# A change to a kernel

A Trainium2 kernel in raw Bass. Each change is traced through the code before it is run; then its result is given, and at the end why.

## The inputs

From the reference program:

~~~python
kernel_name = 'mk_seq_postln_d2_jaxref_r8_59ee39'
~~~

The reference program's inputs, by name, type and shape:

~~~text
L0_attn_x: float32 [16, 256, 256]
L0_attn_W_in: float32 [256, 1312]
L0_attn_A_log: float32 [64]
L0_attn_dt_bias: float32 [64]
L0_attn_B_norm_bias: float32 [1, 64]
L0_attn_C_norm_bias: float32 [1, 64]
L0_attn_W_out: float32 [512, 256]
L0_ffn_wq_gate: int32 [704, 256]
L0_ffn_s_gate: float32 [704]
L0_ffn_wq_up: int32 [704, 256]
L0_ffn_s_up: float32 [704]
L0_ffn_wq_down: int32 [256, 704]
L0_ffn_s_down: float32 [256]
L1_attn_w_qkv: float32 [768, 256]
L1_attn_w_swiglu: float32 [2048, 256]
L1_attn_w_out: float32 [256, 1024]
L1_ffn_W_up: float32 [16, 448, 256]
L1_ffn_W_gate: float32 [16, 448, 256]
L1_ffn_W_down: float32 [16, 256, 448]
L1_ffn_gate_inp: float32 [16, 256]
~~~

## The kernel

This version passes the check below. Parts that the changes do not touch are left out, as marked.

~~~python
from contextlib import ExitStack
import numpy as np
import concourse.bass as bass
from concourse import mybir
F32 = mybir.dt.float32
BF16 = mybir.dt.bfloat16
I32 = mybir.dt.int32
U32 = mybir.dt.uint32
ALU = mybir.AluOpType
ACT = mybir.ActivationFunctionType
AX_X = mybir.AxisListType.X
P = 128
T = 256
NT = T // P
D = 256
DC = D // P
DI = 512
H = 64
HD = DI // H
N = 64
REST = 2 * N + 2 * H + N // 2
LV = 7
# ... lines 23 to 26 left out
NE = 16
TOPK = 4
# ... lines 29 to 39 left out
DVE_A, DVE_B = 20, 16
SUFFIX, PREFIX, STRICT, ONES, SHIFT, EDGE, IDENT = range(LV, LV + 7)
MASK0 = LV + 7
def constant_matrices():
    r, c = np.arange(P)[:, None], np.arange(P)[None, :]
    m = np.zeros((P, MASK0 + LV, P), np.float32)
    for k in range(LV):
# ... lines 47 to 50 left out
        m[:, MASK0 + k] = same & ~right_r & right_c
    m[:, SUFFIX] = r > c
    m[:, PREFIX] = r <= c
    m[:, STRICT] = r < c
    m[:, ONES] = 1
    m[:, SHIFT] = r == c + 1
# ... lines 57 to 59 left out
def tile_count(tokens):
    most = (tokens * TOPK + NE * (P - 1) + NE - 1) // P
    return -(-most // UN) * UN
class Signal:
    def __init__(self, sem, per):
        self.sem, self.per = sem, per
    def at(self, s, k=None):
        return s * self.per + (self.per if k is None else k)
# ... lines 68 to 73 left out
        self.eng, self.sem = eng, sem
# ... lines 75 to 77 left out
    def __init__(self, eng, sem, per):
        self.eng, self.sem, self.per, self.k, self.s = eng, sem, per, 0, 0
    def start(self, s):
        self.s, self.k = s, 0
    def go_on(self, s):
        self.s = s
    def step(self, ins):
        self.k += 1
        ins.then_inc(self.sem, 1)
        self.eng.wait_ge(self.sem, self.s * self.per + self.k)
    def end(self):
        assert self.k == self.per, (self.k, self.per)
def spread(ap, axis, n):
    a = ap.unsqueeze(axis)
    shape = list(a.shape)
# ... lines 93 to 100 stand in the diff
    def one_round(i):
        for name in ORDER:
            s = i + SHIFT_OF[name[0]]
            whole, _, k = name.partition(".")
            if whole in pieces and (not isinstance(i, int) or 0 <= s < nseq):
                pieces[whole](s, *([int(k)] if k else []))
    first, end = 3, max(3, nseq - 1)
    for i in range(-1, first):
        one_round(i)
    if end > first:
        with eng.Fori(first, end) as i:
            one_round(i)
    for i in range(end, nseq + 3):
        one_round(i)
def build(nc, ins, out):
    nseq = ins["x"].shape[0] // T
    ntok = nseq * T
# ... lines 118 to 123 left out
    with ExitStack() as whole:
# ... lines 125 to 127 left out
        layers_block(nc, ins, nseq, cap, ident, small, base, meta_dram, x3_dram)
        experts_block(nc, ins, ntok, cap, ntile, ident, small, base, meta_dram, x3_dram, yk_dram)
        combine_block(nc, nseq, x3_dram, yk_dram, out)
SM_P, SM_E, SM_DST, SM_TRI, SM_I = 0, 1, 1 + NE, 1 + NE + NT * TOPK, 1 + NE + NT * TOPK + NE * NE
def small_constants(ntile):
# ... lines 133 to 138 left out
    s[:, SM_TRI:SM_I] = np.tril(np.ones((NE, NE))).reshape(1, -1)
    s[:, SM_I:] = np.arange(ntile)
    return s
def layers_block(nc, ins, nseq, cap, ident, small, base, meta_dram, x3_dram):
    with ExitStack() as ctx:
        def sb(name, shape, dt=F32):
            return ctx.enter_context(nc.sbuf_tensor(name, shape, dt))
        def sig(name, per):
            return Signal(ctx.enter_context(nc.semaphore(name)), per)
        const = sb("const", [P, MASK0 + LV, P])
# ... lines 149 to 159 left out
        dt_bias = sb("dt_bias", [P, H])
        neg_a = sb("neg_a", [P, H])
        bc_bias = sb("bc_bias", [P, 2, N])
# ... lines 163 to 167 left out
        vl = sb("vl", [P, NT, 2 * H])
        eu = sb("eu", [P, NT, 2 * H])
        rec = sb("rec", [P, NT, 2 * H])
        lnw = sb("lnw", [P, NT, H])
        dt = sb("dt", [P, NT, H])
        d_a = sb("d_a", [P, NT, H])
        ld = sb("ld", [P, NT, H])
        q = sb("q", [P, NT, H])
        g = sb("g", [P, NT, H])
        coef = sb("coef", [P, NT, H])
        dtm = sb("dtm", [P, NT])
        power = sb("power", [P, 4])
        dth = sb("dth", [P, NT, N // 2])
        bcn = sb("bcn", [P, NT, 2, N])
        bct = sb("bct", [P, NT, 2, N])
        bcu = sb("bcu", [P, NT, 2, N])
        bcr = sb("bcr", [P, NT, 2, N])
        ssq = sb("ssq", [P, NT, 2])
        ang = sb("ang", [P, NT, 2, N // 2])
        turns = sb("turns", [P, NT, 2, N // 2])
        cs = sb("cs", [P, NT, 2, N // 2])
        cb = sb("cb", [P, NT])
        bcT = sb("bcT", [N, NT, 2, P])
        decay = sb("decay", [P, LV + 1, NT, H])
        masked = sb("masked", [P, NT, LV, P])
        cb_all = sb("cb_all", [P, NT + 1, P])
# ... lines 194 to 211 left out
        x2n = sb("x2n", [P, NT, D])
        sq_b = sb("sq_b", [P, D])
        scales = sb("scales", [P, 2 * NT])
        qk_ss = sb("qk_ss", [P, NT, 2])
        eq = sb("eq", [P, NT, D])
        wv = sb("wv", [P, NT, 2, D])
        den = sb("den", [P, NT, D])
        yc = sb("yc", [P, NT, D])
        x3 = sb("x3", [P, NT, D])
        x3T = sb("x3T", [P, DC, T])
        logits = sb("logits", [P, NT, NE])
        top = sb("top", [P, NT, 8])
        topi = sb("topi", [P, NT, 8], U32)
        topf = sb("topf", [P, NT, TOPK])
        ez = sb("ez", [P, NT, TOPK])
# ... lines 227 to 233 stand in the diff
        dst = sb("dst", [P, NT, TOPK])
        tok = sb("tok", [P, NT])
        meta = sb("meta", [P, NT, TOPK, 4], U32)
        padding = sb("padding", [P, cap // P, 4], U32)
        pa = ctx.enter_context(nc.psum_tensor("pa", [P, 4, 512], F32))
        pb = ctx.enter_context(nc.psum_tensor("pb", [P, 4, 512], F32))
        ident = ident[:, :]
        def mat(k):
            return const[:, k, :]
        loads = [(const[:, :, :], ins["matrices"]), (ident, ins["matrices"][:, IDENT, :]), (small[:, :], ins["small"]),
                 (w_in[:, :, :], ins["w_in"].rearrange("(c p) n -> p c n", p=P)),
                 (dt_bias[:, :], ins["dt_bias"]), (neg_a[:, :], ins["a_log"]),
                 (bc_bias[:, :, :], ins["bc_bias"]),
                 (w_out[:, :, :], ins["w_out"].rearrange("(c p) n -> p c n", p=P))]
        loads_b = [(w_gate[:, :, :].bitcast(I32), ins["w_gate"].rearrange("(c p) n -> p c n", p=P)),
# ... lines 249 to 288 left out
        masked_ready = sig("masked_ready", 2 * NT)
        cb_copied = sig("cb_copied", 1)
        xg_ready = sig("xg_ready", 1)
        u_ready = sig("u_ready", LV + 1)
        level_done = sig("level_done", LV + 1)
        v_scaled = sig("v_scaled", LV + 1)
        y_added = sig("y_added", LV + 2)
# ... lines 296 to 307 left out
        dve_a = sig("dve_a", DVE_A)
        x1_transposed = sig("x1_transposed", 1)
        x1T_ready = sig("x1T_ready", 1)
        ffn_projected = sig("ffn_projected", FJ)
        ffn_silu = sig("ffn_silu", FJ)
        ffn_h = sig("ffn_h", FJ)
        ffn_out = sig("ffn_out", 1)
        x2_ready = sig("x2_ready", NT)
        x2n_ready = sig("x2n_ready", NT)
        x2_transposed = sig("x2_transposed", 1)
        x2T_ready = sig("x2T_ready", 1)
        qk_projected = sig("qk_projected", NT)
        v_projected = sig("v_projected", 1)
        qk_ss_ready = sig("qk_ss_ready", NT * 2)
        qk_rms_ready = sig("qk_rms_ready", 1)
# ... lines 323 to 329 stand in the diff
        sw_projected = sig("sw_projected", SJ)
        sw_silu = sig("sw_silu", SJ)
        sw_h = sig("sw_h", SJ)
        sw_out = sig("sw_out", NT)
        x3_ready = sig("x3_ready", NT)
        x3_transposed = sig("x3_transposed", 1)
        x3T_ready = sig("x3T_ready", 1)
        logits_done = sig("logits_done", 1)
        logits_copied = sig("logits_copied", 1)
        gap_ready = sig("gap_ready", 1)
        top_exp = sig("top_exp", 1)
        chosen_ready = sig("chosen_ready", 1)
        counted = sig("counted", 1)
        meta_ready = sig("meta_ready", 1)
        x3_stored = sig("x3_stored", 16)
        meta_stored = sig("meta_stored", 16 * NT * TOPK)
        dve_b = sig("dve_b", DVE_B)
        block = ctx.enter_context(nc.Block())
        @block.sync
        def _(sp):
# ... lines 350 to 372 left out
            run_skewed(sp, nseq, {"N0": load_x, "F1": load_rows, "C7": store_x3})
            sp.wait_ge(x3_stored.sem, x3_stored.at(nseq - 1))
        @block.tensor
        def _(pe):
            mm = nc.tensor.matmul
            pe_carrier = Carrier(pe, pe_waited)
            def project(s, first, width, bank, done):
                for t in range(NT):
                    for c in range(DC):
                        last = mm(pa[:, bank + t, 0:width], xT[:, c, t * P:(t + 1) * P],
                                  w_in[:, c, first:first + width], start=c == 0, stop=c == DC - 1)
                    last.then_inc(done.sem, 1)
            def f1(s):
                if isinstance(s, int) and s == 0:
                    pe.wait_ge(setup_loaded.sem, setup_loaded.at(0))
                pe.wait_ge(xT_in.sem, xT_in.at(s))
                if later(s):
                    pe.wait_ge(ynT_ready.sem, ynT_ready.before(s))
                project(s, 2 * DI, REST, 0, rest_projected)
            def f2(s):
                if later(s):
                    pe.wait_ge(norm1[0].sem, norm1[0].before(s))
                project(s, DI, DI, 2, x_projected)
            def f3(s):
                pe.wait_ge(rest_copied.sem, rest_copied.at(s))
                project(s, 0, DI, 0, z_projected)
# ... lines 399 to 411 stand in the diff
                for k in range(LV):
                    mm(pa[:, k // 4, k % 4 * P:(k % 4 + 1) * P], mat(k), d_a[:, :, :].rearrange("p t h -> p (t h)"),
                       start=True, stop=True)
                mm(pa[:, 1, 3 * P:3 * P + H], mat(SUFFIX), d_a[:, 0, :], start=True, stop=True)
                mm(pa[:, 1, 3 * P + H:4 * P], mat(PREFIX), d_a[:, 1, :], start=True, stop=True
                   ).then_inc(decay_sums.sem, 1)
            def a3(s):
                pe.wait_ge(roped.sem, roped.at(s))
                pe.wait_ge(xs_ready.sem, xs_ready.at(s))
                pe_carrier.take()
                for t in range(NT):
                    for m in range(2):
                        last = nc.tensor.transpose(pa[0:N, 3, (2 * t + m) * P:(2 * t + m + 1) * P],
                                                   bcr[:, t, m, :], ident)
                last.then_inc(bc_transposed.sem, 1)
            def a3_late(s):
                pe.wait_ge(bcT_ready.sem, bcT_ready.at(s))
                pe.wait_ge(g_ready.sem, g_ready.at(s))
                for n, (tb, tc) in enumerate(((0, 0), (1, 1), (0, 1))):
                    last = mm(pa[:, 2, n * P:(n + 1) * P], bcT[:, tb, 0, :], bcT[:, tc, 1, :], start=True, stop=True)
                last.then_inc(cb_ready.sem, 1)
            def a4(s, k):
                if k == 0:
                    pe.wait_ge(decay_ready.sem, decay_ready.at(s))
                    pe.wait_ge(masked_ready.sem, masked_ready.at(s, NT))
                    pe.wait_ge(cb_copied.sem, cb_copied.at(s))
                elif k == 2:
                    pe.wait_ge(masked_ready.sem, masked_ready.at(s))
# ... lines 440 to 442 left out
                if k < LV:
                    for t in range(NT):
                        last = mm(pa[:, 2 * (k % 2) + t, :], masked[:, t, k, :], u[:, k % US, t, :],
                                  start=True, stop=True)
                else:
                    last = mm(pa[:, 2 * (k % 2) + 1, :], cb_all[:, 2, :], u[:, k % US, 0, :], start=True, stop=True)
                last.then_inc(level_done.sem, 1)
            def a5(s):
                for t in range(NT):
                    pe.wait_ge(yn_ready.sem, yn_ready.at(s, t + 1))
                    for c in range(DI // P):
                        last = nc.tensor.transpose(pa[:, t, c * P:(c + 1) * P], y[:, t, c * P:(c + 1) * P], ident)
                    last.then_inc(yn_transposed.sem, 1)
            def a6(s):
                for t in range(NT):
                    pe.wait_ge(ynT_ready.sem, ynT_ready.at(s, t + 1))
                    for c in range(DI // P):
                        last = mm(pa[:, 2, t * D:(t + 1) * D], ynT[:, t, c, :], w_out[:, c, :],
# ... lines 461 to 465 left out
            def transposes(rows, ready, done, s, bank=0):
                pe.wait_ge(ready.sem, ready.at(s))
                for c in range(DC):
                    for t in range(NT):
                        last = nc.tensor.transpose(pb[:, bank, c * T + t * P:c * T + (t + 1) * P],
# ... lines 471 to 474 left out
            def b1(s, j):
# ... lines 476 to 480 left out
                for w, weight in enumerate((w_gate, w_up)):
                    for c in range(DC):
                        last = mm(pb[0:rows, 1 + j % 2, w * T:(w + 1) * T], weight[:, c, j * P:j * P + rows],
                                  x1T[:, c, :], start=c == 0, stop=c == DC - 1)
                last.then_inc(ffn_projected.sem, 1)
            def b2(s):
# ... lines 487 to 489 left out
                for t in range(NT):
                    for j in range(FJ):
                        if t == 0 and j == FJ - 1:
                            pe.wait_ge(ffn_h.sem, ffn_h.at(s))
                        rows = min(P, FH - j * P)
                        last = mm(pb[:, 3, t * D:(t + 1) * D], hT[0:rows, j, t * P:(t + 1) * P], w_down[0:rows, j, :],
                                  start=j == 0, stop=j == FJ - 1)
                last.then_inc(ffn_out.sem, 1)
            def b3_first(s):
                transposes(x2n, x2n_ready, x2_transposed, s)
            def b3(s):
                pe.wait_ge(x2T_ready.sem, x2T_ready.at(s))
                for t in range(NT):
                    for c in range(DC):
                        last = mm(pb[:, 1 + t, :], x1T[:, c, t * P:(t + 1) * P], w_qkv[:, c, 0:2 * D],
                                  start=c == 0, stop=c == DC - 1)
                    last.then_inc(qk_projected.sem, 1)
                for t in range(NT):
                    for c in range(DC):
# ... lines 509 to 524 stand in the diff
                if j == 0:
                    pe.wait_ge(ycT_ready.sem, ycT_ready.at(s))
                if j >= 2:
                    pe.wait_ge(sw_h.sem, sw_h.at(s, j - 1))
                for w in range(2):
                    for c in range(DC):
                        o = (1 - w) * SH + j * P
                        last = mm(pb[:, 1 + j % 2, w * T:(w + 1) * T], w_sw[:, c, o:o + P], x1T[:, c, :],
                                  start=c == 0, stop=c == DC - 1)
                last.then_inc(sw_projected.sem, 1)
            def b6(s, t):
                for j in range(SJ):
                    if t == 0 and j in (0, SJ - 1):
                        pe.wait_ge(sw_h.sem, sw_h.at(s, SJ if j else SJ - 1))
                    last = mm(pb[:, 3, t * D:(t + 1) * D], hT[:, j, t * P:(t + 1) * P], w_so[:, j, :],
                              start=j == 0, stop=j == SJ - 1)
                last.then_inc(sw_out.sem, 1)
            def c7(s):
                transposes(x3, x3_ready, x3_transposed, s, 3)
            def c7_late(s):
                pe.wait_ge(x3T_ready.sem, x3T_ready.at(s))
                for t in range(NT):
                    for c in range(DC):
                        last = mm(pb[:, 3, t * NE:(t + 1) * NE], x3T[:, c, t * P:(t + 1) * P], w_route[:, c, :],
                                  start=c == 0, stop=c == DC - 1)
# ... lines 550 to 560 stand in the diff
                                  "B3": b3, "B4": b4, "B5T": b5_first, "B5": b5, "B6": b6, "C7": c7, "C7L": c7_late, "C8": c8})
        @block.scalar
        def _(act):
            act_f = nc.scalar.activation
            act.wait_ge(setup_loaded.sem, setup_loaded.at(0))
            act_f(neg_a[:, :], neg_a[:, :], ACT.Exp).then_inc(a_exp.sem, 1)
            def f1(s):
                for t in range(NT):
                    act.wait_ge(rest_projected.sem, rest_projected.at(s, t + 1))
                    act_f(rest[:, t, :], pa[:, t, 0:REST], ACT.Copy).then_inc(rest_copied.sem, 1)
            def f2(s):
                act.wait_ge(v_ready.sem, v_ready.at(s))
                act_f(eu[:, :, :], vl[:, :, :], ACT.Exp).then_inc(eu_ready.sem, 1)
            def f4(s, k):
                if k == 0:
                    act.wait_ge(w_ready.sem, w_ready.at(s))
                    act_f(lnw[:, :, :], vl[:, :, 0:H], ACT.Ln).then_inc(ln_ready.sem, 1)
                if k != 1:
                    return
                for t in range(NT):
                    act.wait_ge(x_projected.sem, x_projected.at(s, t + 1))
                    act_f(xs[:, t, :], pa[:, 2 + t, :], ACT.Silu).then_inc(xs_ready.sem, 1)
            def f3(s):
                for t in range(NT):
                    act.wait_ge(z_projected.sem, z_projected.at(s, t + 1))
                    act_f(zs[:, t, :], pa[:, t, :], ACT.Silu).then_inc(zs_ready.sem, 1)
            def a2(s):
                act.wait_ge(ang_ready.sem, ang_ready.at(s))
                act_f(cs[:, :, :, :], ang[:, :, :, :], ACT.Sin).then_inc(sin_ready.sem, 1)
            def a2_late(s):
                act.wait_ge(decay_sums.sem, decay_sums.at(s))
                act_f(decay[:, :, :, :].rearrange("p k t h -> p (k t h)"),
                      pa[:, 0:2, :].rearrange("p b n -> p (b n)"), ACT.Exp).then_inc(decay_ready.sem, 1)
            def a3(s):
                act.wait_ge(bc_transposed.sem, bc_transposed.at(s))
                act_f(bcT[:, :, :, :].rearrange("n t m l -> n (t m l)"), pa[0:N, 3, :], ACT.Copy
                      ).then_inc(bcT_ready.sem, 1)
            def a3_late(s):
                act.wait_ge(cb_ready.sem, cb_ready.at(s))
                act_f(cb_all[:, :, :].rearrange("p a b -> p (a b)"), pa[:, 2, 0:3 * P], ACT.Copy
                      ).then_inc(cb_copied.sem, 1)
            def a5(s):
# ... lines 603 to 606 left out
                for t in range(NT):
                    act.wait_ge(yn_transposed.sem, yn_transposed.at(s, t + 1))
                    act_f(ynT[:, t, :, :].rearrange("p c l -> p (c l)"), pa[:, t, :], ACT.Copy
# ... lines 610 to 612 left out
            def transposed(done, ready, s, to=x1T, bank=0):
                act.wait_ge(done.sem, done.at(s))
                act_f(to[:, :, :].rearrange("p c t -> p (c t)"), pb[:, bank, :], ACT.Copy).then_inc(ready.sem, 1)
            def b1_first(s):
                transposed(x1_transposed, x1T_ready, s)
            def b1(s, j):
# ... lines 619 to 622 left out
                act_f(sg[0:rows, j % 2, :], pb[0:rows, 1 + j % 2, 0:T], ACT.Silu,
# ... lines 624 to 626 left out
            def b3(s):
                for t in range(NT):
                    act.wait_ge(qk_projected.sem, qk_projected.at(s, t + 1))
                    for m in range(2):
                        act_f(sq_b[:, :], pb[:, 1 + t, m * D:(m + 1) * D], ACT.Square,
# ... lines 632 to 634 left out
                for t in range(NT):
                    act_f(wv[:, t, 0, :], pb[:, 1 + t, D:2 * D], ACT.Exp, scale=qk_ss[:, t, 1:2]
                          ).then_inc(k_exp.sem, 1)
                for t in range(NT):
                    act_f(eq[:, t, :], pb[:, 1 + t, 0:D], ACT.Exp, scale=qk_ss[:, t, 0:1]).then_inc(q_exp.sem, 1)
            def b5_first(s):
                transposed(yc_transposed, ycT_ready, s)
            def b5(s, j):
# ... lines 643 to 645 left out
                act_f(sg[:, j % 2, :], pb[:, 1 + j % 2, 0:T], ACT.Silu).then_inc(sw_silu.sem, 1)
            def c7(s):
                transposed(x3_transposed, x3T_ready, s, x3T, 3)
            def c7_late(s):
                act.wait_ge(logits_done.sem, logits_done.at(s))
                act_f(logits[:, :, :].rearrange("p t e -> p (t e)"), pb[:, 3, 0:NT * NE], ACT.Copy
# ... lines 652 to 655 left out
            run_skewed(act, nseq, {"F1": f1, "F2": f2, "F3": f3, "F4": f4, "A2": a2, "A2L": a2_late, "A3": a3,
                                   "A3L": a3_late, "A5": a5, "B1T": b1_first, "B1": b1, "B3T": b3_first, "B3": b3, "B5T": b5_first,
                                   "B5": b5, "C7": c7, "C7L": c7_late, "C8": c8})
        @block.gpsimd
        def _(pool):
# ... lines 661 to 679 left out
            def f1(s):
                pa_.start(s)
                pool.wait_ge(bc_squares.sem, bc_squares.at(s))
                root_mean(pa_, ssq[:, :, :].rearrange("p t m -> p (t m)"), N, 1e-6).then_inc(bc_rms.sem, 1)
            def a5(s):
# ... lines 685 to 687 left out
            def a6(s):
                deviation(pa_, norm1, mv1, s)
                pa_.end()
            def b2(s):
# ... lines 692 to 696 left out
                                                 ALU.mult, ALU.add))
                nc.gpsimd.tensor_tensor(scales[:, :], scales[:, :], power[:, :], ALU.pow).then_inc(norm2[1].sem, 1)
            def b3(s):
                pool.wait_ge(qk_ss_ready.sem, qk_ss_ready.at(s))
                pb_.step(root_mean(pb_, qk_ss[:, :, :].rearrange("p t m -> p (t m)"), D, RMS_EPS))
                carrier.take()
                nc.gpsimd.tensor_scalar(qk_ss[:, :, 0:1], qk_ss[:, :, 0:1], -1.0, None, ALU.mult
                                        ).then_inc(qk_rms_ready.sem, 1)
            def a2(s):
                pool.wait_ge(g_ready.sem, g_ready.at(s))
                pool.wait_ge(xs_ready.sem, xs_ready.at(s))
                nc.gpsimd.tensor_tensor(heads(xg[:, :, :]), heads(xs[:, :, :]), spread(g[:, :, :], 3, HD), ALU.mult
                                        ).then_inc(xg_ready.sem, 1)
                pool.wait_ge(coef_ready.sem, coef_ready.at(s))
                nc.gpsimd.tensor_tensor(heads(y[:, :, :]), heads(xs[:, :, :]), spread(coef[:, :, :], 3, HD), ALU.mult
# ... lines 712 to 722 stand in the diff
                pool.wait_ge(y_added.sem, y_added.at(s, k + 1))
                nc.gpsimd.tensor_tensor(y[:, first:NT, :], y[:, first:NT, :], v[:, k % 2, first:NT, :], ALU.add
                                        ).then_inc(y_added.sem, 1)
            def b6(s, t):
                if t < NT - 1:
                    return
                deviation(pb_, norm3, mv2, s)
                pb_.end()
            def d8(s):
                if isinstance(s, int) and s == 0:
                    pool.wait_ge(padding_stored.sem, padding_stored.at(0))
                pool.wait_ge(meta_ready.sem, meta_ready.at(s))
                carrier.take()
                for t in range(NT):
                    for j in range(TOPK):
# ... lines 738 to 745 stand in the diff
            vec = nc.vector
            carrier = Carrier(dve, dve_waited)
            ca = Chain(dve, dve_a.sem, DVE_A)
            cb_ = Chain(dve, dve_b.sem, DVE_B)
            dve.wait_ge(setup_loaded.sem, setup_loaded.at(0))
# ... lines 751 to 756 stand in the diff
            for t in range(NT):
                last = vec.tensor_scalar(tok[:, t:t + 1], small[:, SM_P:SM_P + 1], float(t * P), None, ALU.add)
            last.then_inc(setup_done.sem, 1)
            dve.wait_ge(setup_done.sem, setup_done.at(0))
            def b_and_c():
                return rest[:, :, 0:2 * N].rearrange("p t (m n) -> p t m n", n=N)
            def f1(s):
                ca.start(s)
                dve.wait_ge(rest_copied.sem, rest_copied.at(s))
                o = 2 * N
                ca.step(vec.tensor_tensor(vl[:, :, 0:H], rest[:, :, o:o + H], spread(dt_bias[:, :], 1, NT), ALU.add))
                vec.tensor_scalar(vl[:, :, H:2 * H], rest[:, :, o + H:o + 2 * H], -1.0, None, ALU.mult)
                vec.tensor_scalar(vl[:, :, 0:H], vl[:, :, 0:H], 0.0, -9.3, ALU.min, ALU.max).then_inc(v_ready.sem, 1)
                bc = b_and_c()
                ca.step(vec.tensor_tensor(bct[:, :, :, :], bc, bc, ALU.mult))
                vec.tensor_reduce(ssq[:, :, :], bct[:, :, :, :], AX_X, ALU.add).then_inc(bc_squares.sem, 1)
# ... lines 773 to 775 left out
            def f4(s, k):
                if k == 0:
                    dve.wait_ge(bc_rms.sem, bc_rms.at(s))
                    ca.step(vec.tensor_tensor(bcn[:, :, :, :], b_and_c(), spread(ssq[:, :, :], 3, N), ALU.mult))
                    ca.step(vec.tensor_tensor(bcn[:, :, :, :], bcn[:, :, :, :], spread(bc_bias[:, :, :], 1, NT),
                                              ALU.mult))
                    dve.wait_ge(w_ready.sem, w_ready.at(s))
                    vec.tensor_scalar(rec[:, :, 0:H], vl[:, :, 0:H], -1.0, None, ALU.add)
                    ca.step(vec.tensor_copy(rec[:, :, H:2 * H], vl[:, :, H:2 * H]))
# ... lines 785 to 789 left out
                ca.step(vec.tensor_tensor(dt[:, :, :], eu[:, :, 0:H], rec[:, :, 0:H], ALU.mult))
# ... lines 791 to 793 left out
                vec.tensor_tensor(d_a[:, :, :], dt[:, :, :], spread(neg_a[:, :], 1, NT), ALU.mult)
                vec.tensor_tensor(ld[:, :, :], dt[:, :, :], rec[:, :, H:2 * H], ALU.mult)
                ca.step(vec.tensor_reduce(dtm[:, :], dt[:, :, :], AX_X, ALU.add))
                vec.tensor_tensor(q[:, :, :], dt[:, :, :], ld[:, :, :], ALU.subtract)
                for t in range(NT):
                    last = vec.tensor_scalar(dth[:, t, :], rest[:, t, REST - N // 2:REST], dtm[:, t:t + 1], 1.0 / H,
                                             ALU.mult, ALU.mult)
                last.then_inc(steps_ready.sem, 1)
            def a2(s):
                ca.go_on(s)
                dve.wait_ge(shifted.sem, shifted.at(s))
                cum = pa[:, 2, 2 * H:2 * H + N].rearrange("p (t n) -> p t n", t=NT)
# ... lines 806 to 815 left out
                vec.tensor_tensor(g[:, :, :], ld[:, :, :], pa[:, 2, 0:2 * H].rearrange("p (t h) -> p t h", t=NT),
                                  ALU.add).then_inc(g_ready.sem, 1)
                dve.wait_ge(sin_ready.sem, sin_ready.at(s))
                half = N // 2
                def halves(ap):
                    return ap.rearrange("p t m (f n) -> p t (m f) n", n=half)
                vec.tensor_tensor(halves(bct[:, :, :, :]), halves(bcn[:, :, :, :]), spread(cs[:, :, 0, :], 2, 4), ALU.mult)
                ca.step(vec.tensor_tensor(halves(bcu[:, :, :, :]), halves(bcn[:, :, :, :]), spread(cs[:, :, 1, :], 2, 4),
                                          ALU.mult))
                vec.tensor_tensor(bcr[:, :, :, 0:half], bct[:, :, :, 0:half], bcu[:, :, :, half:N], ALU.add)
                vec.tensor_tensor(bcr[:, :, :, half:N], bct[:, :, :, half:N], bcu[:, :, :, 0:half], ALU.subtract
# ... lines 827 to 829 left out
                ca.step(vec.tensor_reduce(cb[:, :], bct[:, :, 0, :], AX_X, ALU.add))
                vec.tensor_tensor(coef[:, :, :], ld[:, :, :], spread(cb[:, :], 2, H), ALU.mult
# ... lines 832 to 835 left out
            def decayed(s, k):
                tiles = NT if k < LV else 1
                if k >= US:
                    dve.wait_ge(level_done.sem, level_done.at(s, k - US + 1))
                vec.tensor_tensor(heads(u[:, k % US, 0:tiles, :]), heads(xg[:, 0:tiles, :]),
                                  spread(decay[:, k, 0:tiles, :], 3, HD), ALU.mult).then_inc(u_ready.sem, 1)
            def a4(s, k):
                first = 0 if k < LV else 1
# ... lines 844 to 847 left out
                vec.tensor_tensor(heads(v[:, k % 2, first:NT, :]), heads(pa[:, b + first:b + NT, :]),
                                  spread(decay[:, k, first:NT, :], 3, HD), ALU.mult).then_inc(v_scaled.sem, 1)
            def a5(s):
# ... lines 851 to 855 left out
            def a6(s):
# ... lines 857 to 859 left out
                ca.step(vec.tensor_tensor(r1[:, :, :], x_row[:, :, :], pa[:, 2, :].rearrange("p (t d) -> p t d", t=NT),
# ... lines 861 to 865 left out
                if isinstance(s, int) and s == 0:
# ... lines 867 to 876 left out
                    vec.tensor_tensor(w_down[:, 0:FJ - 1, :], w_down[:, 0:FJ - 1, :], spread(s_down[:, :], 1, FJ - 1),
# ... lines 878 to 894 left out
            def b1(s, j):
                rows = min(P, FH - j * P)
                dve.wait_ge(ffn_silu.sem, ffn_silu.at(s, j + 1))
                vec.scalar_tensor_tensor(hT[0:rows, j, :], pb[0:rows, 1 + j % 2, T:2 * T], s_gu[0:rows, 1, j:j + 1],
                                         sg[0:rows, j % 2, :], ALU.mult, ALU.mult).then_inc(ffn_h.sem, 1)
            def b2(s):
                cb_.start(s)
                dve.wait_ge(ffn_out.sem, ffn_out.at(s))
                dve.wait_ge(x1_ready.sem, x1_ready.at(s))
                cb_.step(vec.tensor_tensor(r2[:, :, :], pb[:, 3, :].rearrange("p (t d) -> p t d", t=NT), x1[:, :, :],
                                           ALU.add))
                statistics(cb_, r2, st2, mv2, norm2)
            def b2_late(s):
                dve.wait_ge(norm2[1].sem, norm2[1].at(s))
                for o, to, done in ((NT, x2n, x2n_ready), (0, x2, x2_ready)):
                    for t in range(NT):
                        vec.tensor_scalar(to[:, t, :], r2[:, t, :], mv2[:, t, 0:1], scales[:, o + t:o + t + 1],
                                          ALU.subtract, ALU.mult).then_inc(done.sem, 1)
            def b3(s):
                dve.wait_ge(v_projected.sem, v_projected.at(s))
                for t in range(NT):
# ... lines 916 to 930 stand in the diff
                                  ).then_inc(sw_h.sem, 1)
            def b6(s, t):
                if t < NT - 1:
                    return
                dve.wait_ge(sw_out.sem, sw_out.at(s))
                cb_.step(vec.scalar_tensor_tensor(r2[:, :, :], x2[:, :, :], 2.0,
                                                  pb[:, 3, :].rearrange("p (t d) -> p t d", t=NT), ALU.mult, ALU.add))
                if later(s):
                    dve.wait_ge(x3_stored.sem, x3_stored.before(s))
                layer_norm(cb_, s, r2, st2, mv2, norm3, x3, x3_ready)
            def c7_late(s):
                cb_.go_on(s)
                dve.wait_ge(logits_copied.sem, logits_copied.at(s))
                carrier.take()
                for t in range(NT):
                    last = vec.max(top[:, t, :], logits[:, t, :])
                cb_.step(last)
                carrier.take()
                for t in range(NT):
                    vec.max_index(topi[:, t, :], top[:, t, :], logits[:, t, :])
                vec.tensor_tensor(ez[:, :, :], top[:, :, 0:TOPK], top[:, :, 0:1].broadcast_to([P, NT, TOPK]),
                                  ALU.subtract).then_inc(gap_ready.sem, 1)
                dve.wait_ge(gap_ready.sem, gap_ready.at(s))
                cb_.step(vec.tensor_copy(topf[:, :, :], topi[:, :, 0:TOPK]))
                for t in range(NT):
# ... lines 956 to 963 stand in the diff
                cb_.step(vec.tensor_reduce(esum[:, :], ez[:, :, :], AX_X, ALU.add))
                cb_.step(vec.reciprocal(esum[:, :], esum[:, :]))
                if later(s):
                    dve.wait_ge(meta_stored.sem, meta_stored.before(s))
                vec.tensor_tensor(meta[:, :, :, 2].bitcast(F32), ez[:, :, :], spread(esum[:, :], 2, TOPK), ALU.mult)
                vec.tensor_copy(meta[:, :, :, 0], dst[:, :, :])
                cb_.step(vec.tensor_copy(meta[:, :, :, 1], spread(tok[:, :], 2, TOPK)))
                vec.tensor_scalar(dst[:, :, :], dst[:, :, :], float(T * TOPK), None, ALU.add)
                vec.tensor_scalar(tok[:, :], tok[:, :], float(T), None, ALU.add)
                dve.wait_ge(counted.sem, counted.at(s))
                cb_.step(vec.tensor_tensor(pos[:, :, :], pb[:, 3, 0:NT * NE].rearrange("p (t e) -> p t e", t=NT),
                                           spread(base[:, :], 1, NT), ALU.add))
                vec.tensor_tensor(base[:, :], base[:, :], pb[:, 3, NT * NE:(NT + 1) * NE], ALU.add)
                for t in range(NT):
                    last = vec.tensor_tensor(hot_pos[:, t, :, :], hot[:, t, :, :], spread(pos[:, t, :], 1, TOPK), ALU.mult)
                cb_.step(last)
                cb_.step(vec.tensor_reduce(slot_f[:, :, :], hot_pos[:, :, :, :], AX_X, ALU.add))
# ... lines 981 to 984 left out
                cb_.end()
            run_skewed(dve, nseq, {"F1": f1, "F2": f2, "F4": f4, "A2": a2, "A2L": a2_late, "AU": decayed, "A4": a4, "A5": a5,
                                   "A6": a6, "B1": b1, "B2": b2, "B2L": b2_late, "B3": b3, "B4": b4, "B5": b5,
                                   "B6": b6, "C7L": c7_late, "C8": c8})
def heads(ap):
    return ap.rearrange("p t (h d) -> p t h d", d=HD)
def experts_block(nc, ins, ntok, cap, ntile, ident, small, base, meta_dram, x3_dram, yk_dram):
# ... lines 992 to 994 left out
    with ExitStack() as ctx:
        def sb(name, shape, dt=F32):
            return ctx.enter_context(nc.sbuf_tensor(name, shape, dt))
        def sig(name, per):
            return Signal(ctx.enter_context(nc.semaphore(name)), per)
# ... lines 1000 to 1021 left out
        py = ctx.enter_context(nc.psum_tensor("py", [P, 512], F32))
# ... lines 1023 to 1043 left out
        def piece_views(e, k):
            if k < 2 * DC:
                return P, EH, lambda part: w_ug[:, e, part, k // 2, k % 2 * EH:(k % 2 + 1) * EH]
            j = (k - 2 * DC) * EJ // 2
            return EC, EJ // 2 * D, lambda part: w_dn[:, e, part, j:j + EJ // 2, :].rearrange("p j d -> p (j d)")
# ... lines 1049 to 1097 left out
            def step(r, m):
                parts(r, m, 4, run=load_meta)
                pieces_of(r, m, load_piece, SS)
            steps(sp, step, -1, ntile)
        @block.tensor
        def _(pe):
            mm = nc.tensor.matmul
# ... lines 1105 to 1112 left out
            def up_gate(r, m):
# ... lines 1114 to 1120 left out
                for w in range(2):
                    n = 0
                    for c in range(DC):
                        for xp, wp in ((0, 0), (0, 1), (1, 0)):
                            last = mm(pu[:, 2 * b + w, 0:EH], xh[:, b, xp, c, :],
# ... lines 1126 to 1138 left out
            def down(r, m):
# ... lines 1140 to 1146 left out
                for j in range(EJ):
                    for hp, wp in ((0, 0), (0, 1), (1, 0)):
                        last = mm(py[:, 0:D], hh[:, b, hp, j, :], w_dn[:, bass.ds(e, 1), wp, j, :],
# ... lines 1150 to 1153 left out
            def step(r, m):
                parts(r, m, 0, run=up_gate)
                parts(r, m, -1, run=transpose_h)
                parts(r, m, 1, run=transpose_x)
                parts(r, m, -2, run=down)
            steps(pe, step, -1, ntile + 2)
        @block.scalar
        def _(act):
            act_f = nc.scalar.activation
            def high(e, k):
                n = e * pieces + k
                rows, width, part = piece_views(e, k)
                act.wait_ge(piece_in[n % SS].sem, piece_in[n % SS].at(n // SS))
                act_f(part(0), stage[0:rows, n % SS, 0:width], ACT.Copy).then_inc(high_done.sem, 1)
# ... lines 1168 to 1187 left out
            def step(r, m):
                pieces_of(r, m, high)
                parts(r, m, -1, run=h_part)
                parts(r, m, 1, run=x_part)
                parts(r, m, 0, run=gate_part)
            steps(act, step, -1, ntile + 2)
        @block.vector
        def _(dve):
# ... lines 1196 to 1201 left out
            chain.step(vec.tensor_tensor(tri[:, :, :], small[:, SM_TRI:SM_I].rearrange("p (a b) -> p a b", a=NE),
                                         spread(tiles_of[:, :], 1, NE), ALU.mult))
            chain.step(vec.tensor_reduce(upto[:, :], tri[:, :, :], AX_X, ALU.add))
            number = small[0:1, SM_I:SM_I + ntile]
            chain.step(vec.tensor_tensor(passed[:, :, :], spread(upto[0:1, :], 1, ntile), spread(number, 2, NE), ALU.is_le))
            chain.step(vec.tensor_reduce(tile_e[:, :], passed[:, :, :], AX_X, ALU.add))
            chain.step(vec.tensor_tensor(passed[:, :, :], passed[:, :, :], spread(tiles_of[0:1, :], 1, ntile), ALU.mult))
            chain.step(vec.tensor_reduce(tile_o[:, :], passed[:, :, :], AX_X, ALU.add))
# ... lines 1210 to 1215 left out
            def low(e, k):
                n = e * pieces + k
                rows, width, part = piece_views(e, k)
                dve.wait_ge(high_done.sem, n + 1)
                vec.tensor_tensor(part(1), stage[0:rows, n % SS, 0:width], part(0), ALU.subtract
# ... lines 1221 to 1247 left out
            def step(r, m):
                pieces_of(r, m, low)
                parts(r, m, -1, run=h_part)
                parts(r, m, 1, run=x_part)
                parts(r, m, 0, run=hidden)
                parts(r, m, -2, run=y_part)
# ... lines 1254 to 1275 left out
            def step(r, m):
                parts(r, m, -3, run=scatter)
                parts(r, m, 3, run=gather)
# ... lines 1279 to 1283 left out
def combine_block(nc, nseq, x3_dram, yk_dram, out):
    CS = 4 if nseq % 4 == 0 else 1
    with ExitStack() as ctx:
        def sb(name, shape, dt=F32):
            return ctx.enter_context(nc.sbuf_tensor(name, shape, dt))
        def sig(name, per):
            return Signal(ctx.enter_context(nc.semaphore(name)), per)
# ... lines 1291 to 1307 left out
        def sequences(eng, run):
            for i in range(min(2 * CS, nseq)):
                run(i, i % CS, i // CS)
            if nseq > 2 * CS:
                with eng.Fori(2, nseq // CS) as r:
# ... lines 1313 to 1325 left out
        def _(pool):
# ... lines 1327 to 1329 left out
            def deviation(i, m, r):
# ... lines 1331 to 1335 left out
                nc.gpsimd.tensor_tensor(mv[:, m, :, 1:2], mv[:, m, :, 1:2], spread(power[:, :], 1, NT), ALU.pow
# ... lines 1337 to 1339 left out
        def _(dve):
# ... lines 1341 to 1343 left out
            def sums(i, m, r):
# ... lines 1345 to 1368 left out
            def step(i, m, r):
                sums(i, m, r)
                if later(i):
                    norm(i - 1, (m - 1) % CS, r + (m - 1) // CS)
            sequences(dve, step)
            norm(nseq - 1, CS - 1, nseq // CS - 1)
        @block.scalar
        def _(act):
# ... lines 1377 to 1381 left out
            for m in range(CS):
                act.wait_ge(stored[m].sem, stored[m].at(nseq // CS - 1))
def host_arrays(i):
# ... lines 1385 to 1389 left out
    return {
        "x": x, "xT": x.T,
        "w_in": a("L0_attn_W_in"), "w_out": a("L0_attn_W_out"),
        "a_log": np.broadcast_to(a("L0_attn_A_log"), (P, H)),
        "dt_bias": np.broadcast_to(a("L0_attn_dt_bias"), (P, H)),
        "bc_bias": np.broadcast_to(np.concatenate([a("L0_attn_B_norm_bias"), a("L0_attn_C_norm_bias")], 0), (P, 2, N)),
# ... lines 1396 to 1415 left out
~~~

## The check

Each version is built for the chip and then run in the instruction-level simulator with its race detector on. The run must end, and the outputs must be finite and agree with the reference within bounds. A version can fail by a data race, a semaphore race, a deadlock, NaN or inf, wrong values, a read of memory that it has not written, or a refusal by the build. The simulator fills memory that was never written with NaN and refuses most reads of bytes that still belong to an earlier tile. The race detector takes semaphore waits and drains, with what follows from them, as order. Queue order serves between TensorE's matmuls and transposes, except in the row-tile case below; on another engine it does not order a compute instruction's write after an earlier compute instruction's read, whatever the distance. It also counts as data races, when nothing orders them, two engines on one PSUM bank and 32-partition quadrant, reads included; two matmuls from different row tiles of one tiling mode into one bank and quadrant; and two Pool instructions in which different Q7 cores both read or both write the same 16 partitions, the cores being counted from each operand's start partition. A wait on an engine's compute instruction covers its earlier compute instructions. Most reads of SBUF or PSUM bytes last written under another tensor's name are refused, padding included.

## Change 1, to the kernel above

~~~diff
--- before.py
+++ after.py
@@ -93,8 +93,8 @@
     shape[axis] = n
     return a.broadcast_to(shape)
 ORDER = (["F1", "D8", "F2", "B1T", "F4.0", "C7", "B1.0", "C7L", "B1.1", "F4.1", "B1.2", "F4.2", "B1.3", "B1.4"]
-         + ["C8", "B1.5", "A2", "B2", "F3", "N0", "A3", "B2L", "B3T", "A2L", "AU.0", "AU.1", "AU.2", "AU.3", "A3L", "B3"]
-         + ["A4.0", "A4.1", "B4", "A4.2", "AU.4", "A4.3", "AU.5", "B5T", "B5.0", "B5.1", "A4.4", "AU.6"]
+         + ["C8", "B1.5", "A2", "B2", "F3", "N0", "A3", "B2L", "B3T", "A2L", "AU.0", "AU.1", "AU.2", "AU.3", "A3L", "B3", "A3M"]
+         + ["A4.0", "A4.1", "B4.0", "B4.1", "A4.2", "AU.4", "A4.3", "AU.5", "B5T", "B5.0", "B5.1", "A4.4", "AU.6"]
          + ["B5.2", "A4.5", "AU.7", "B5.3", "A4.6", "B5.4", "A4.7", "B5.5", "B5.6", "B5.7", "B6.0", "A5", "B6.1", "A6"])
 SHIFT_OF = {"N": 1, "F": 0, "A": 0, "B": -1, "C": -2, "D": -3}
 def run_skewed(eng, nseq, pieces):
@@ -227,7 +227,8 @@
         esum = sb("esum", [P, NT])
         hot = sb("hot", [P, NT, TOPK, NE])
         hot_pos = sb("hot_pos", [P, NT, TOPK, NE])
-        chosen = sb("chosen", [P, NT, NE])
+        chosen = sb("chosen", [P, NT, NE], BF16)
+        count_mats = sb("count_mats", [P, 2, P], BF16)
         pos = sb("pos", [P, NT, NE])
         slot_f = sb("slot_f", [P, NT, TOPK])
         slot = sb("slot", [P, NT, TOPK], U32)
@@ -323,7 +324,8 @@
         k_exp = sig("k_exp", NT)
         q_exp = sig("q_exp", NT)
         wv_ready = sig("wv_ready", NT)
-        cumulated = sig("cumulated", NT)
+        w_cumulated = sig("w_cumulated", 1)
+        v_cumulated = sig("v_cumulated", 1)
         yc_ready = sig("yc_ready", 1)
         yc_transposed = sig("yc_transposed", 1)
         ycT_ready = sig("ycT_ready", 1)
@@ -399,13 +401,11 @@
             def a2(s):
                 pe.wait_ge(steps_ready.sem, steps_ready.at(s))
                 pe.wait_ge(xs_ready.sem, xs_ready.at(s, 1))
-                mm(pa[:, 2, 0:H], mat(SHIFT), q[:, 0, :], start=True, stop=False)
+                mm(pa[:, 2, 0:2 * H], mat(SHIFT), q[:, :, :].rearrange("p t h -> p (t h)"), start=True, stop=False)
                 mm(pa[:, 2, 0:H], mat(EDGE), q[:, 1, :], start=False, stop=True)
-                mm(pa[:, 2, H:2 * H], mat(SHIFT), q[:, 1, :], start=True, stop=True)
                 o = 2 * H
-                mm(pa[:, 2, o:o + N // 2], mat(PREFIX), dth[:, 0, :], start=True, stop=True)
+                mm(pa[:, 2, o:o + N], mat(PREFIX), dth[:, :, :].rearrange("p t n -> p (t n)"), start=True, stop=False)
                 o += N // 2
-                mm(pa[:, 2, o:o + N // 2], mat(PREFIX), dth[:, 1, :], start=True, stop=False)
                 mm(pa[:, 2, o:o + N // 2], mat(ONES), dth[:, 0, :], start=False, stop=True).then_inc(shifted.sem, 1)
             def a2_late(s):
                 pe.wait_ge(zs_ready.sem, zs_ready.at(s))
@@ -509,16 +509,16 @@
                         last = mm(pb[:, 3, t * D:(t + 1) * D], x1T[:, c, t * P:(t + 1) * P], w_qkv[:, c, 2 * D:3 * D],
                                   start=c == 0, stop=c == DC - 1)
                 last.then_inc(v_projected.sem, 1)
-            def b4(s):
-                pe.wait_ge(q_exp.sem, q_exp.at(s))
-                for t in range(NT):
-                    pe.wait_ge(wv_ready.sem, wv_ready.at(s, t + 1))
-                    rhs = wv[:, t, :, :].rearrange("p a d -> p (a d)")
-                    last = mm(pb[:, 1 + t, :], mat(PREFIX), rhs, start=True, stop=t == 0)
-                    if t == 1:
-                        last = mm(pb[:, 1 + t, :], mat(ONES), wv[:, 0, :, :].rearrange("p a d -> p (a d)"),
-                                  start=False, stop=True)
-                    last.then_inc(cumulated.sem, 1)
+            def b4(s, part):
+                if part == 0:
+                    pe.wait_ge(q_exp.sem, q_exp.at(s))
+                else:
+                    pe.wait_ge(wv_ready.sem, wv_ready.at(s))
+                o = part * D
+                mm(pb[:, 1, o:o + D], mat(PREFIX), wv[:, 0, part, :], start=True, stop=True)
+                mm(pb[:, 2, o:o + D], mat(PREFIX), wv[:, 1, part, :], start=True, stop=False)
+                last = mm(pb[:, 2, o:o + D], mat(ONES), wv[:, 0, part, :], start=False, stop=True)
+                last.then_inc((v_cumulated if part else w_cumulated).sem, 1)
             def b5_first(s):
                 transposes(yc, yc_ready, yc_transposed, s)
             def b5(s, j):
@@ -550,11 +550,12 @@
                 last.then_inc(logits_done.sem, 1)
             def c8(s):
                 pe.wait_ge(chosen_ready.sem, chosen_ready.at(s))
-                mm(pb[:, 3, 0:NE], mat(STRICT), chosen[:, 0, :], start=True, stop=True)
-                mm(pb[:, 3, NE:2 * NE], mat(STRICT), chosen[:, 1, :], start=True, stop=False)
-                mm(pb[:, 3, NE:2 * NE], mat(ONES), chosen[:, 0, :], start=False, stop=True)
-                mm(pb[:, 3, 2 * NE:3 * NE], mat(ONES), chosen[:, 0, :], start=True, stop=False)
-                mm(pb[:, 3, 2 * NE:3 * NE], mat(ONES), chosen[:, 1, :], start=False, stop=True
+                strict, ones = count_mats[:, 0, :], count_mats[:, 1, :]
+                mm(pb[:, 3, 0:NE], strict, chosen[:, 0, :], start=True, stop=True)
+                mm(pb[:, 3, NE:2 * NE], strict, chosen[:, 1, :], start=True, stop=False)
+                mm(pb[:, 3, NE:2 * NE], ones, chosen[:, 0, :], start=False, stop=True)
+                mm(pb[:, 3, 2 * NE:3 * NE], ones, chosen[:, 0, :], start=True, stop=False)
+                mm(pb[:, 3, 2 * NE:3 * NE], ones, chosen[:, 1, :], start=False, stop=True
                    ).then_inc(counted.sem, 1)
             run_skewed(pe, nseq, {"F1": f1, "F2": f2, "F3": f3, "A2": a2, "A2L": a2_late, "A3": a3, "A3L": a3_late,
                                   "A4": a4, "A5": a5, "A6": a6, "B1T": b1_first, "B1": b1, "B2": b2, "B3T": b3_first,
@@ -712,11 +713,14 @@
                                         ).then_inc(y_added.sem, 1)
             def a3_late(s):
                 pool.wait_ge(cb_copied.sem, cb_copied.at(s))
-                for k0, k1 in ((0, 2), (2, LV)):
-                    for t in range(NT):
-                        nc.gpsimd.tensor_tensor(masked[:, t, k0:k1, :], spread(cb_all[:, t, :], 1, k1 - k0),
-                                                const[:, MASK0 + k0:MASK0 + k1, :], ALU.mult
-                                                ).then_inc(masked_ready.sem, 1)
+                mask(s, 0, 2)
+            def a3_rest(s):
+                mask(s, 2, LV)
+            def mask(s, k0, k1):
+                for t in range(NT):
+                    nc.gpsimd.tensor_tensor(masked[:, t, k0:k1, :], spread(cb_all[:, t, :], 1, k1 - k0),
+                                            const[:, MASK0 + k0:MASK0 + k1, :], ALU.mult
+                                            ).then_inc(masked_ready.sem, 1)
             def a4(s, k):
                 first = 0 if k < LV else 1
                 pool.wait_ge(v_scaled.sem, v_scaled.at(s, k + 1))
@@ -738,8 +742,8 @@
                         nc.gpsimd.indirect_dma_start(
                             out=meta_dram, out_offset=bass.IndirectOffsetOnAxis(ap=slot[:, t, j:j + 1], axis=0),
                             in_=meta[:, t, j, :], in_offset=None).then_inc(meta_stored.sem, 16)
-            run_skewed(pool, nseq, {"F1": f1, "A2": a2, "A3L": a3_late, "A4": a4, "A5": a5, "A6": a6, "B2": b2, "B3": b3,
-                                    "B6": b6, "D8": d8})
+            run_skewed(pool, nseq, {"F1": f1, "A2": a2, "A3L": a3_late, "A3M": a3_rest, "A4": a4, "A5": a5, "A6": a6, "B2": b2,
+                                    "B3": b3, "B6": b6, "D8": d8})
             pool.wait_ge(meta_stored.sem, meta_stored.at(nseq - 1))
         @block.vector
         def _(dve):
@@ -751,6 +755,7 @@
             dve.wait_ge(a_exp.sem, a_exp.at(0))
             vec.tensor_scalar(neg_a[:, :], neg_a[:, :], -1.0, None, ALU.mult)
             vec.tensor_scalar(bc_bias[:, 1, :], bc_bias[:, 1, :], float(N) ** -0.5, None, ALU.mult)
+            vec.tensor_copy(count_mats[:, :, :], const[:, STRICT:ONES + 1, :])
             vec.memset(base[:, :], 0.0)
             vec.memset(meta[:, :, :, :], 0)
             vec.tensor_copy(dst[:, :, :].rearrange("p t j -> p (t j)"), small[:, SM_DST:SM_TRI])
@@ -916,15 +921,18 @@
                     dve.wait_ge(k_exp.sem, k_exp.at(s, t + 1))
                     vec.tensor_tensor(wv[:, t, 1, :], wv[:, t, 0, :], pb[:, 3, t * D:(t + 1) * D], ALU.mult
                                       ).then_inc(wv_ready.sem, 1)
-            def b4(s):
+            def b4(s, part):
+                if part == 1:
+                    dve.wait_ge(v_cumulated.sem, v_cumulated.at(s))
+                    vec.tensor_tensor(yc[:, :, :], den[:, :, :], pb[:, 1:1 + NT, D:2 * D], ALU.mult
+                                      ).then_inc(yc_ready.sem, 1)
+                    return
                 dve.wait_ge(q_exp.sem, q_exp.at(s))
                 cb_.step(vec.tensor_scalar(eq[:, :, :], eq[:, :, :], 1.0, None, ALU.add))
-                dve.wait_ge(cumulated.sem, cumulated.at(s))
+                dve.wait_ge(w_cumulated.sem, w_cumulated.at(s))
                 cb_.step(vec.scalar_tensor_tensor(den[:, :, :], pb[:, 1:1 + NT, 0:D], 1e-6, eq[:, :, :],
                                                   ALU.add, ALU.mult))
                 cb_.step(vec.reciprocal(den[:, :, :], den[:, :, :]))
-                vec.tensor_tensor(yc[:, :, :], den[:, :, :], pb[:, 1:1 + NT, D:2 * D], ALU.mult
-                                  ).then_inc(yc_ready.sem, 1)
             def b5(s, j):
                 dve.wait_ge(sw_silu.sem, sw_silu.at(s, j + 1))
                 vec.tensor_tensor(hT[:, j, :], pb[:, 1 + j % 2, T:2 * T], sg[:, j % 2, :], ALU.mult
@@ -956,8 +964,9 @@
                     last = vec.tensor_tensor(hot[:, t, :, :], spread(small[:, SM_E:SM_DST], 1, TOPK),
                                              spread(topf[:, t, :], 2, NE), ALU.is_equal)
                 cb_.step(last)
-                vec.tensor_reduce(chosen[:, :, :], hot[:, :, :, :].rearrange("p t j e -> p t e j"), AX_X, ALU.add
-                                  ).then_inc(chosen_ready.sem, 1)
+                with nc.allow_low_precision(reason="sums of at most one one are exact"):
+                    vec.tensor_reduce(chosen[:, :, :], hot[:, :, :, :].rearrange("p t j e -> p t e j"), AX_X, ALU.add
+                                      ).then_inc(chosen_ready.sem, 1)
             def c8(s):
                 cb_.go_on(s)
                 dve.wait_ge(top_exp.sem, top_exp.at(s))
~~~

### Trace

1. The hunks, in order.
- ORDER: "A3M" follows "B3"; "B4" becomes "B4.0", "B4.1".
- `chosen` becomes BF16; new `count_mats` [P, 2, P] BF16.
- `cumulated` (per NT) becomes `w_cumulated` and `v_cumulated` (per 1).
- PE `a2`: merged matmuls into `pa` bank 2, columns 0:192.
- PE `b4(s, part)`: `pb` banks 1 and 2, columns 0:256 for part 0, 256:512 for part 1.
- PE `c8`: bf16 operands, `pb` bank 3.
- Pool `a3_late` splits into masks 0:2 and `a3_rest` masks 2:7; `masked_ready`.
- Pool dispatch gains "A3M".
- DVE setup writes `count_mats`.
- DVE `b4(s, part)`: `den` in part 0, `yc` in part 1.
- DVE `c7_late`: the reduce into `chosen` under `allow_low_precision`.

2. Dispatch. `"B4.0".partition(".")` gives "B4" and k = "0", a non-empty string, so `b4(s, 0)` is called. PE and DVE both print `"B4": b4` and both take `part`. The printed ACT, Pool and SP dictionaries have no "B4". "A3M" has shift 0 and exists only on Pool. All calls match their signatures.

3. PE `b4`, unrolled. For sequence s, with nothing between the two pieces in ORDER:
- part 0: `pe.wait_ge(q_exp.sem, q_exp.at(s))`, value 2s+2; matmuls to `pb[:, 1, 0:256]`, `pb[:, 2, 0:256]` twice; `w_cumulated` reaches s+1.
- part 1: `pe.wait_ge(wv_ready.sem, wv_ready.at(s))`, value 2s+2; matmuls to `pb[:, 1, 256:512]`, `pb[:, 2, 256:512]` twice; `v_cumulated` reaches s+1.

Part 0 no longer waits for `wv_ready`. Is `wv[:, t, 0, :]` written? ACT `b3` writes it (`k_exp`) before the `eq` activations, and a wait on an engine's compute instruction covers its earlier compute instructions, so `q_exp.at(s)` orders it. The same wait covers ACT's reads of banks 1 and 2. DVE `b3` reads `wv[:, t, 0, :]` and bank 3 only, so part 0 is clear of it. Part 1 reads `wv[:, t, 1, :]` after both `wv_ready` increments.

4. Accumulation bits in `b4`. Bank 2 gets start=True at 0:256 and then the ONES add, before start=True at 256:512 and its add. The Trainium skill, "PSUM — Partial Sum Buffer", states that a first matmul clears the written-bits of the bank but not the data. Each group finishes before the next start, so the sums equal the old ones.

5. DVE `b4` part 0 against PE `b4` part 1. The DVE lines:
`dve.wait_ge(w_cumulated.sem, w_cumulated.at(s))`
`cb_.step(vec.scalar_tensor_tensor(den[:, :, :], pb[:, 1:1 + NT, 0:D], 1e-6, eq[:, :, :], ...))`
This reads banks 1 and 2, columns 0:256, all 128 partitions. PE part 1 writes banks 1 and 2, columns 256:512, all 128 partitions. Does anything order the two?
- Read after the writes would need DVE to wait on `v_cumulated`. That wait stands only under `part == 1`, after the `den` read. `w_cumulated.at(s)` = s+1 is raised by the last matmul of part 0 and covers nothing later.
- Writes after the read would need PE to wait on a DVE instruction at or after the `den` read. Its only wait is `wv_ready.at(s)`, raised in DVE `b3`, which precedes "B4.0" in ORDER. The `dve_b` steps are waited on by DVE itself.
- A path through a third engine needs a PE wait between the two parts, and both functions are printed whole with no other wait.

First trip, s = 0 (round i = 1): `w_cumulated` = 1 releases DVE, `wv_ready` = 2 releases PE part 1, and both touch banks 1 and 2. For s = 2 the values are 3 and 6; for s = nseq−1 they are nseq and 2·nseq. The pattern is the same on every trip. The old code waited on `cumulated.at(s)` = 2s+2, after every matmul. The same PSUM page states that different columns of one bank and quadrant still collide, and the check counts two engines on one bank and quadrant as a data race. No line orders this pair.

6. DVE `b4` part 1. `v_cumulated.at(s)` covers all six matmuls, and `den` is ordered by the `cb_.step` on the reciprocal. `b4` still makes three `cb_.step` calls, so DVE_B = 16 holds. PE `b5` overwrites banks 1 and 2 after `ycT_ready`, which follows `yc_ready`. Closed.

7. PE `a2`, H = 64, N = 64. Matmul 1 (start) writes columns 0:128 with SHIFT over both tiles. Matmul 2 adds EDGE·q[:, 1] onto 0:64, where the bits are set. Columns 64:128 keep SHIFT·q[:, 1]. Matmul 3 (start) clears the bits and writes 128:192, since `dth` flattens to 2×32 = 64 columns. Matmul 4 adds ONES·dth[:, 0] onto 160:192, just set. The values equal the old layout. Columns 64:128 and 128:160 receive no stop=True; the last-matmul flag has no effect on the data, and whether the builder checks open groups is not printed. The two waits and the `shifted` increment on the last matmul are unchanged.

8. `count_mats` and `chosen`. STRICT = 9 and ONES = 10, so `const[:, 9:11, :]` has shape [128, 2, 128] and matches. The copy follows the `setup_loaded` wait and precedes the `setup_done` increment. PE `c8` waits on `chosen_ready`, a later DVE instruction, which covers the copy. Both matmul operands are bf16, the entries are 0 or 1, and PSUM sums in fp32, so the counts are exact. The bf16 reduce carries its low-precision allowance. SBUF grows by 512 bytes and shrinks by 64 per partition, too little to sum.

9. Pool masks. `masked_ready` gets 2 increments in A3L and 2 in A3M, 4 = 2·NT, in the old order. PE waits for `at(s, NT)` at k = 0 and `at(s)` at k = 2. A3M has no wait of its own, but it follows the `cb_copied.at(s)` wait on the same queue; Pool `b3` now sits between. That wait also orders the overwrite of `masked` after the previous sequence's PE `a4`, through `cb_ready`. Can a cycle form? Pool B3 waits on `qk_ss_ready` from ACT B3, which waits on PE B3. All stand before A4.0 in ORDER and none needs `masked_ready`. ACT's next overwrite of `cb_all` follows PE A3L of s+1, which follows PE's k = 2 wait on all four masks. No cycle and no new hazard.

10. Weighing. Steps 2, 4 and 6 to 9 close on printed lines; the open-group question of step 7 is only a possibility. Step 5 is an unordered pair on `pb` banks 1 and 2, all four quadrants, present on every schedule from sequence 0: PE part 1 writes columns 256:512 while DVE reads columns 0:256 for `den`. The bytes are disjoint, so the first sign is expected to be the race detector's bank-conflict report. The forecast is a data race.

Verdict before the run: it fails with a data race (chance of passing: 4 in 100).

### Result

The version failed with a data race.

~~~text
PsumBankConflict: PSUM bank conflict (core 0): DVE READ(pb) and the earlier PE WRITE(pb) both use PSUM bank 5, partitions 0-31, and nothing orders them: the earlier instruction is PE instruction #155 and engine DVE is only synchronized with PE instructions through #154.
Prior Instruction I-372 :  PE Matmult wait:S[wv_ready]>=2 out=[dt.float32@pb_set+768:[[2048, 128], [1, 256]]] in=[dt.float32@wv_set+256:[[1024, 128], [1, 256]], dt.float32@const_set+1024:[[2688, 128], [1, 128]]] start_tensor_calc=True stop_tensor_calc=True tile_size=(128, 128) tile_position=(0, 0) 
Current Instruction I-2824 : DVE TensorScalarPtr wait:S[w_cumulated]>=1 out=[dt.float32@den_set:[[512, 128], [1, 512]]] in=[dt.float32@pb_set+512:[[2048, 128], [512, 2], [1, 256]], 0.000001, dt.float32@eq_set:[[512, 128], [1, 512]]] op0=AluOpType.add reverse0=False op1=AluOpType.mult reverse1=False apply_transpose=False is_tensor_scalar_addr=False is_scalar_tensor_tensor=True is_tensor_tensor_scan=False negate_second_output=False  update:S[dve_b]++1
~~~

## Trying a fix

Step 5 found this fault. Matmul I-372, released by `wv_ready` >= 2, writes from element 768, columns 256:512 of `pb` bank 1 (bank 5 in the message); the `den` instruction I-2824, released by `w_cumulated` >= 1, reads that bank, synchronized only through PE #154. A repair needs separate banks per part, keeping the overlap.

~~~diff
--- before.py
+++ after.py
@@ -515,8 +515,7 @@
                 else:
                     pe.wait_ge(wv_ready.sem, wv_ready.at(s))
-                o = part * D
-                mm(pb[:, 1, o:o + D], mat(PREFIX), wv[:, 0, part, :], start=True, stop=True)
-                mm(pb[:, 2, o:o + D], mat(PREFIX), wv[:, 1, part, :], start=True, stop=False)
-                last = mm(pb[:, 2, o:o + D], mat(ONES), wv[:, 0, part, :], start=False, stop=True)
+                mm(pb[:, 1 + part, 0:D], mat(PREFIX), wv[:, 0, part, :], start=True, stop=True)
+                mm(pb[:, 1 + part, D:2 * D], mat(PREFIX), wv[:, 1, part, :], start=True, stop=False)
+                last = mm(pb[:, 1 + part, D:2 * D], mat(ONES), wv[:, 0, part, :], start=False, stop=True)
                 last.then_inc((v_cumulated if part else w_cumulated).sem, 1)
             def b5_first(s):
@@ -925,5 +924,5 @@
                 if part == 1:
                     dve.wait_ge(v_cumulated.sem, v_cumulated.at(s))
-                    vec.tensor_tensor(yc[:, :, :], den[:, :, :], pb[:, 1:1 + NT, D:2 * D], ALU.mult
+                    vec.tensor_tensor(yc[:, :, :], den[:, :, :], pb[:, 2, :].rearrange("p (t d) -> p t d", t=NT), ALU.mult
                                       ).then_inc(yc_ready.sem, 1)
                     return
@@ -931,5 +930,5 @@
                 cb_.step(vec.tensor_scalar(eq[:, :, :], eq[:, :, :], 1.0, None, ALU.add))
                 dve.wait_ge(w_cumulated.sem, w_cumulated.at(s))
-                cb_.step(vec.scalar_tensor_tensor(den[:, :, :], pb[:, 1:1 + NT, 0:D], 1e-6, eq[:, :, :],
+                cb_.step(vec.scalar_tensor_tensor(den[:, :, :], pb[:, 1, :].rearrange("p (t d) -> p t d", t=NT), 1e-6, eq[:, :, :],
                                                   ALU.add, ALU.mult))
                 cb_.step(vec.reciprocal(den[:, :, :], den[:, :, :]))
~~~

Part 0 now fills only bank 1 and part 1 only bank 2, two tiles of 256 columns each, so the `den` read shares no bank with part 1. `q_exp` still covers ACT's reads of both banks, and `ycT_ready` still guards their reuse. The second start in a bank clears bits of a finished group only. Wait counts are unchanged. The remaining risk is a second fault in the merged `a2` matmuls, the masks or the bf16 counts. Chance of passing: 88 in 100.

The patched version passed the check.

With part 0 in bank 1 and part 1 in bank 2 the race detector reports no unordered access in `b4`; the patched version was not run on a chip. The patch cures the fault by separating the banks. It adds no wait, and it keeps the split and its overlap of the `den` work with the part 1 matmuls. The merged `a2`, the masks and the bf16 counts passed only together with it.

## Why change 1 failed

The rule is printed in the check and stated in the Trainium skill, "PSUM — Partial Sum Buffer": two engines may not use one PSUM bank and quadrant without order, even on different columns. The earlier kernel's `dve.wait_ge(cumulated.sem, cumulated.at(s))` covered every matmul of `b4`.

A chip would be harmed when the accesses overlap in time (not run): that page reports a collision error with status 1004 and mostly wrong data for colliding reads.

The trace in hindsight. Step 5 decided it, and it holds: it named the engines, the banks, both column ranges and the two waits before the run.

The overwrite order of `cb_all` in step 9 rested on the `pe.wait_ge(masked_ready...)` lines, which are printed; the rest of PE `a4` is partly left out. The patched version keeps the merged `a2`, the bf16 `count_mats` and `chosen`, and the A3M split, so the open-group doubt of step 7 is settled for the builder and the simulator.

To carry over. When a matmul stage is split into parts with separate semaphores so that another engine can read early, list the PSUM banks and quadrants that the later part writes, and check that the early read touches none of them or that a wait orders the two. Disjoint columns of one bank and quadrant do not separate two engines.
